# A change to a kernel

A Trainium2 kernel in Tile for eight cores. Each change is traced through the code before it is run; then its result is given, and at the end why.

## The inputs

From the reference program:

~~~python
kernel_name = 'mk_sandwich_d2_jaxref_r4_d745db'
~~~

The reference program's inputs, by name, type and shape, before any split over the cores:

~~~text
L0_attn_x: bfloat16 [4, 1024, 256]
L0_attn_wq: bfloat16 [256, 256]
L0_attn_bq: bfloat16 [256]
L0_attn_wk: bfloat16 [256, 256]
L0_attn_bk: bfloat16 [256]
L0_attn_wv: bfloat16 [256, 256]
L0_attn_bv: bfloat16 [256]
L0_attn_wo: bfloat16 [256, 256]
L0_attn_bo: bfloat16 [256]
L0_ffn_sg_w: bfloat16 [512, 256]
L0_ffn_su_w: bfloat16 [512, 256]
L0_ffn_sd_w: bfloat16 [256, 512]
L0_ffn_router_w: bfloat16 [8, 256]
L0_ffn_routing_bias: bfloat16 [8]
L0_ffn_wg: bfloat16 [8, 512, 256]
L0_ffn_wu: bfloat16 [8, 512, 256]
L0_ffn_wd: bfloat16 [8, 256, 512]
L1_attn_Wq: bfloat16 [256, 256]
L1_attn_bq: bfloat16 [256]
L1_attn_Wk: bfloat16 [256, 64]
L1_attn_bk: bfloat16 [64]
L1_attn_Wv: bfloat16 [256, 64]
L1_attn_bv: bfloat16 [64]
L1_attn_Wo: bfloat16 [256, 256]
L1_attn_bo: bfloat16 [256]
L1_ffn_gate_w: bfloat16 [8, 256]
L1_ffn_W1: bfloat16 [8, 384, 256]
L1_ffn_W2: bfloat16 [8, 256, 192]
L1_ffn_Ws1: bfloat16 [768, 256]
L1_ffn_Ws2: bfloat16 [256, 384]
~~~

## The kernel

This version passes the check below. Parts that the changes do not touch are left out, as marked.

~~~python
import concourse.bass as bass
import concourse.tile as tile
from concourse import mybir
from concourse.masks import make_identity
BF = mybir.dt.bfloat16
F32 = mybir.dt.float32
ALU = mybir.AluOpType
ACT = mybir.ActivationFunctionType
AX = mybir.AxisListType
RG = [list(range(8))]
SHIFT = 160.0
def input_shard_spec():
    r8 = ("core_a", "core_b", "hbm")
    r4 = ("core_a", "core_b")
    return {
        "L0_attn_x": (None, r8, None),
        "L0_ffn_wg": (r8, None, None),
        "L0_ffn_wu": (r8, None, None),
        "L0_ffn_wd": (r8, None, None),
        "L0_ffn_sg_w": (r4, "hbm"),
        "L0_ffn_su_w": (r4, "hbm"),
        "L0_ffn_sd_w": ("hbm", r4),
# ... lines 23 to 25 left out
def kernel(tc, ins, outs):
    nc = tc.nc
    out = outs[0]
    with tc.sbuf_pool(name="cst", bufs=1) as cst, tc.sbuf_pool(name="wk", bufs=2) as wk, tc.sbuf_pool(
        name="wk3", bufs=3
    ) as wk3, tc.psum_pool(name="psc", bufs=2) as psc, tc.psum_pool(name="pgen", bufs=2) as pgen, tc.psum_pool(
        name="pacc", bufs=1
    ) as pacc, tc.psum_pool(name="pav", bufs=1) as pav:
        def ct(shape, dt, name):
            return cst.tile(shape, dt, name=name)
        with tc.manual_schedule():
            emit(tc, nc, ins, out, cst, wk, wk3, psc, pgen, pacc, pav)
def emit(tc, nc, ins, out, cst, wk, wk3, psc, pgen, pacc, pav):
    def ct(shape, dt, name):
        return cst.tile(shape, dt, name=name)
    kp = "(k p) n -> p k n"
    DMA = nc.sync.dma_start
    x0 = ct([128, 4, 256], BF, "x0")
    wkv = ct([128, 2, 512], BF, "wkv")
    bkvr = ct([1, 512], BF, "bkvr")
    bqr = ct([1, 256], BF, "bqr")
    bor = ct([1, 256], BF, "bor")
# ... lines 48 to 58 left out
    sgu = ct([128, 3, 128], BF, "sgu")
    wg = ct([128, 4, 256], BF, "wg")
    wu = ct([128, 4, 256], BF, "wu")
    wd = ct([128, 2, 512], BF, "wd")
# ... lines 63 to 95 left out
    ident = ct([128, 128], BF, "ident")
    make_identity(nc, ident[:])
    ones = ct([1, 512], BF, "ones")
# ... lines 99 to 109 left out
    wo0f = ct([128, 2, 256], F32, "wo0f")
    wq1 = ct([128, 2, 4, 4, 32], BF, "wq1")
    wk1 = ct([128, 2, 4, 32], BF, "wk1")
    def gen(dt=F32, n=512):
        return pgen.tile([128, n], dt, name="gen")
    def sct():
        return psc.tile([128, 1024], F32, name="sc")
    def transp(dst, src, np_=128):
        nc.tensor.transpose(dst, src, ident[0:np_, 0:np_])
    def copy(act, o, s):
        if act:
            nc.scalar.copy(o, s)
        else:
            nc.vector.tensor_copy(o, s)
    def stats(src):
        st = wk3.tile([128, 6], F32, name="st")
        mv = wk3.tile([128, 2], F32, name="mv")
        ve = wk3.tile([128, 1], F32, name="ve")
        rs = wk3.tile([128, 1], F32, name="rs")
        nc.vector.bn_stats(st[:], src)
        nc.vector.bn_aggr(mv[:], st[:])
        nc.gpsimd.tensor_scalar(ve[:], mv[:, 1:2], 1e-5, 1.0, ALU.add, ALU.mult)
        nc.gpsimd.tensor_tensor(rs[:], ve[:], nhalf[:], ALU.pow)
        return mv, rs
    def ln_tile(dst, src, mv, rs):
        nc.vector.tensor_scalar(dst, src, mv[:, 0:1], rs[:], ALU.subtract, ALU.mult)
    def drain(g):
        for _ in g:
            pass
    def seq(*gs):
        for g in gs:
            yield from g
    def weave(main, side, ratio):
        acc = 0.0
        live = True
        for _ in main:
            acc += ratio
            while live and acc >= 1:
                acc -= 1
                live = next(side, "end") != "end"
            yield
        yield from side
    xT0 = ct([128, 2, 512], BF, "xT0")
    kvc = ct([128, 4, 2, 17], F32, "kvc")
    qT0 = ct([128, 2, 512], F32, "qT0")
    xn0 = [wk3.tile([128, 256], BF, name="xn") for _ in range(2)]
    ln0 = [stats(x0[:, b, :]) for b in range(3)]
    def l0_in(b):
        if b == 1:
            ln0.append(stats(x0[:, 3, :]))
        xn = wk3.tile([128, 256], BF, name="xn")
        ln_tile(xn[:], x0[:, b, :], *ln0[b])
        tp = gen(BF, 1024)
        for kk in range(2):
            transp(tp[:, kk * 128 : kk * 128 + 128], xn[:, kk * 128 : kk * 128 + 128])
        nc.scalar.copy(
            xT0[:, :, b * 128 : b * 128 + 128], tp[:, 0:256].rearrange("p (k t) -> p k t", k=2)
        )
    def l0_kv(b):
        ps = sct()
        for kk in range(2):
            nc.tensor.matmul(
                ps[:, 0:512], xT0[:, kk, b * 128 : b * 128 + 128], wkv[:, kk, :], start=kk == 0, stop=False
            )
        nc.tensor.matmul(ps[:, 0:512], ones[:, 0:128], bkvr[:], start=False, stop=True)
        kf = wk.tile([128, 256], BF, name="kf")
        vf = wk.tile([128, 2, 129], BF, name="vf")
        mn = wk.tile([128, 256], F32, name="mn")
        ex = wk.tile([128, 256], F32, name="ex")
        nc.gpsimd.memset(vf[:, :, 128:129], 1.0)
        nc.scalar.activation(mn[:], ps[:, 0:256], ACT.Relu, scale=-1.0)
        nc.scalar.activation(ex[:], mn[:], ACT.Exp, scale=-1.0)
        nc.scalar.copy(vf[:, :, 0:128], ps[:, 256:512].rearrange("p (j n) -> p j n", j=2))
        nc.vector.scalar_tensor_tensor(kf[:], ps[:, 0:256], 0.0, ex[:], ALU.max, ALU.add)
        return ps, kf, vf
    def l0_state(b, ps, kf, vf):
        for j in range(2):
            nc.tensor.matmul(
                ps[:, 512 + j * 129 : 641 + j * 129],
                kf[:, j * 128 : j * 128 + 128],
                vf[:, j, :],
                start=j == 0,
                stop=True,
                skip_group_check=True,
            )
        tm = wk.tile([128, 2, 8, 16], F32, name="tm")
        p3 = ps[:, 512:770].rearrange("p (j n) -> p j n", j=2)
        nc.vector.tensor_tensor(
            tm[:],
            p3[:, :, 0:128].rearrange("p j (h e) -> p j h e", e=16),
            mask[:].unsqueeze(1).unsqueeze(3).to_broadcast([128, 2, 8, 16]),
            ALU.mult,
        )
        nc.vector.reduce_sum(kvc[:, b, :, 0:16], tm[:].rearrange("p j h e -> p j e h"), axis=AX.X)
        nc.vector.tensor_copy(kvc[:, b, :, 16], p3[:, :, 128])
    def l0_q(j):
        ps = gen()
        js = slice(j * 128, j * 128 + 128)
        for kk in range(2):
            nc.tensor.matmul(ps[:], wq0[:, kk, js], xT0[:, kk, :], start=kk == 0, stop=False)
        nc.tensor.matmul(ps[:], bqr[:, js], ones[:], start=False, stop=True)
        mq = wk.tile([128, 512], F32, name="wb")
        eq = wk.tile([128, 512], F32, name="wb1")
        nc.scalar.activation(mq[:], ps[:], ACT.Relu, scale=-1.0)
        nc.scalar.activation(eq[:], mq[:], ACT.Exp, scale=-1.0)
        nc.vector.scalar_tensor_tensor(qT0[:, j, :], ps[:], 0.0, eq[:], ALU.max, ALU.add)
    l0_in(0)
    l0_in(1)
    held = None
    for b in range(4):
        cur = l0_kv(b)
        if b + 2 < 4:
            l0_in(b + 2)
        if held:
            l0_state(b - 1, *held)
        held = cur
    l0_state(3, *held)
    kva = ct([128, 8, 136], F32, "evl")
    with tc.collective(replica_groups=RG, shared_outs=[kva[:]], sems=1) as cc:
        (rsem,) = cc.sems
        inc = cc.remote_dma_broadcast_einops(
            kva[:], kvc[:].rearrange("p b j e -> p (b j e)"), remote_sem=rsem, repeat="R p f -> S p R f"
        )
        cc.wait_inc(rsem, inc, acquire=[kva[:]])
    mysh = ct([128, 384], BF, "mysh")
    evsh = ct([128, 8, 384], BF, "evsh")
    myw = [ct([128, 768], BF, "myw%d" % i) for i in range(4)]
    evw = [ct([128, 8, 768], BF, "evw%d" % i) for i in range(4)]
    myl = ct([128, 1280], BF, "myl")
    def gather(dst, src):
        with tc.collective(replica_groups=RG, shared_outs=[dst[:]], sems=1) as cc:
            (rsem,) = cc.sems
            inc = cc.remote_dma_broadcast_einops(dst[:], src[:], remote_sem=rsem, repeat="R p f -> S p R f")
            cc.wait_inc(rsem, inc, acquire=[dst[:]])
    def w0_share():
        ps = gen(BF, 1024)
        for a in range(3):
            transp(ps[:, a * 128 : a * 128 + 128], sgu[:, a, :])
        nc.scalar.copy(mysh[:, 0:128], ps[:, 0:128])
        nc.scalar.mul(mysh[:, 128:256], ps[:, 128:256], 0.5)
        nc.scalar.copy(mysh[:, 256:384], ps[:, 256:384])
    def w0_expert(i):
        ps = gen(BF, 1024)
        for kk in range(2):
            ks = slice(kk * 128, kk * 128 + 128)
            transp(ps[:, kk * 128 : kk * 128 + 128], wg[:, i, ks])
            transp(ps[:, 256 + kk * 128 : 384 + kk * 128], wu[:, i, ks])
            transp(ps[:, 512 + kk * 128 : 640 + kk * 128], wd[:, kk, i * 128 : i * 128 + 128])
        copy(i % 2 == 0, myw[i][:], ps[:, 0:768])
    l0_q(0)
    w0_share()
    l0_q(1)
    for i in range(4):
        w0_expert(i)
    with tc.collective(
        replica_groups=RG, shared_outs=[evsh[:]] + [e[:] for e in evw], sems=5
    ) as cc:
        incs = []
        for k, (d, s) in enumerate([(evsh, mysh)] + list(zip(evw, myw))):
# ... lines 269 to 275 left out
    rwT = ct([128, 2, 8], F32, "rwT")
    gwT = ct([128, 2, 8], F32, "gwT")
    ps = gen(BF, 1024)
    for kk in range(2):
        ks = slice(kk * 128, kk * 128 + 128)
        transp(ps[:, kk * 8 : kk * 8 + 8], rw[:, ks], 8)
        transp(ps[:, 16 + kk * 8 : 24 + kk * 8], gw[:, ks], 8)
    nc.scalar.copy(rwT[:].rearrange("p k e -> p (k e)"), ps[:, 0:16])
    nc.scalar.copy(gwT[:].rearrange("p k e -> p (k e)"), ps[:, 16:32])
    nc.scalar.copy(wo0f[:], wo0[:])
    xr = ct([128, 4, 256], F32, "xr")
    xT = ct([128, 2, 512], BF, "xT")
    def chain(b, src, xin, rT, lg_of, act):
        mv1, rs1 = stats(src)
        yield
        t = wk.tile([128, 256], F32, name="ct")
        nmr = wk.tile([128, 1], F32, name="nmr")
        nc.vector.scalar_tensor_tensor(t[:], src, rs1[:], xin, ALU.mult, ALU.add)
        nc.vector.scalar_tensor_tensor(nmr[:], mv1[:, 0:1], -1.0, rs1[:], ALU.mult, ALU.mult)
        mv2, rs2 = stats(t[:])
        nc.gpsimd.tensor_scalar(xr[:, b, :], t[:], 1.0, nmr[:], ALU.mult, ALU.add)
        yield
        bt = slice(b * 128, b * 128 + 128)
        if rT is None:
            xf = wk.tile([128, 256], BF, name="xfb")
            ln_tile(xf[:], t[:], mv2, rs2)
            yield
            ps = gen(BF, 1024)
            for kk in range(2):
                transp(ps[:, kk * 128 : kk * 128 + 128], xf[:, kk * 128 : kk * 128 + 128])
            copy(act, xT[:, :, bt], ps[:, 0:256].rearrange("p (k t) -> p k t", k=2))
            yield
            return
        xf = wk.tile([128, 256], F32, name="xf")
        ln_tile(xf[:], t[:], mv2, rs2)
        yield
        ps = gen()
        for kk in range(2):
            nc.tensor.transpose(ps[:, kk * 128 : kk * 128 + 128], xf[:, kk * 128 : kk * 128 + 128], identf[:])
        xTf = wk.tile([128, 2, 128], F32, name="tm")
        nc.vector.tensor_copy(xTf[:], ps[:, 0:256].rearrange("p (k t) -> p k t", k=2))
        nc.gpsimd.tensor_copy(xT[:, :, bt], xTf[:])
        yield
        ps = gen()
        for kk in range(2):
            nc.tensor.matmul(ps[:, 0:8], xTf[:, kk, :], rT[:, kk, :], start=kk == 0, stop=kk == 1)
        yield from lg_of(b, ps[:, 0:8])
    xw, wbs = {}, {}
    wts0 = [ct([128, 8], BF, "wts%d" % b) for b in range(4)]
    def bcast_w(dst, lhs, act):
        n = len(lhs)
        for q in range(0, n, 4):
            m = min(4, n - q)
            ps = gen()
            for k in range(m):
                nc.tensor.matmul(
                    ps[:, k * 128 : k * 128 + 128], lhs[q + k], ident[:], start=k == 0, stop=True, skip_group_check=True
                )
            copy(act, dst[:, q : q + m, :].rearrange("p e t -> p (e t)"), ps[:, 0 : m * 128])
            yield
    def small(n, dt=F32):
        return wk.tile([128, 8], dt, name=n)
    def route0(act):
        def f(b, lp):
            lg, th, pr, pm, m8 = small("lg"), small("th8"), small("pr"), small("pm"), small("m8")
            sm = wk.tile([128, 1], F32, name="sm")
            wts = wts0[b]
            nc.vector.tensor_tensor(lg[:], lp, rb[:], ALU.add)
            nc.scalar.activation(th[:], lg[:], ACT.Tanh, scale=0.5)
            nc.vector.max(m8[:], lg[:])
            yield
            nc.vector.tensor_scalar(pr[:], th[:], 1.0, None, ALU.add)
            nc.vector.scalar_tensor_tensor(pm[:], lg[:], m8[:, 1:2], pr[:], ALU.is_ge, ALU.mult)
            nc.vector.reduce_sum(sm[:], pm[:], axis=AX.X)
            nc.vector.reciprocal(sm[:], sm[:])
            nc.vector.tensor_scalar(wts[:], pm[:], sm[:], 0.5, ALU.mult, ALU.mult)
            yield
        return f
    def scale_x(b, act):
        wb = wk.tile([128, 8, 128], BF, name="wb")
        yield from bcast_w(wb, [wts0[b][:, e : e + 1].to_broadcast([128, 128]) for e in range(8)], act)
        xw[b] = wk.tile([128, 8, 2, 128], BF, name="xw")
        for e in range(8):
            nc.gpsimd.tensor_tensor(
                xw[b][:, e, :, :],
                xT[:, :, b * 128 : b * 128 + 128],
                wb[:, e : e + 1, :].to_broadcast([128, 2, 128]),
                ALU.mult,
            )
            if e % 2:
                yield
    def route1(act):
        def f(b, lp):
            lg, pr, pm, m8, nm = small("lg"), small("pr"), small("pm"), small("m8"), small("th8")
            sm = wk.tile([128, 1], F32, name="sm")
            wts = small("wts", BF)
            nc.vector.tensor_copy(lg[:], lp)
            nc.vector.max(m8[:], lg[:])
            nc.vector.tensor_scalar(nm[:], lg[:], m8[:, 0:1], None, ALU.subtract)
            nc.scalar.activation(pr[:], nm[:], ACT.Exp)
            yield
            nc.vector.reduce_sum(sm[:], pr[:], axis=AX.X)
            nc.vector.scalar_tensor_tensor(pm[:], lg[:], m8[:, 1:2], pr[:], ALU.is_ge, ALU.mult)
            nc.vector.reciprocal(sm[:], sm[:])
            nc.vector.tensor_scalar(wts[:], pm[:], sm[:], 0.5, ALU.mult, ALU.mult)
            wr = wk.tile([128, 8, 64], BF, name="wr")
            nc.gpsimd.tensor_copy(wr[:], wts[:].unsqueeze(2).to_broadcast([128, 8, 64]))
            yield
            lhs = []
            for p in range(4):
                for k in range(2):
                    lhs.append(wts[:, 2 * p + k : 2 * p + k + 1].to_broadcast([128, 128]))
                lhs.append(wr[:, 2 * p : 2 * p + 2, :].rearrange("p a c -> p (a c)"))
            wbs[b] = wk.tile([128, 12, 128], BF, name="wb1")
            yield from bcast_w(wbs[b], lhs, act)
        return f
    def ffn(units, silu, tiles, acc):
        n = len(units)
        hs = {}
        def gu(t):
            gl, ul, sc, _ = units[t]
            w = len(gl) * 128
            ps = tiles(t)
            first = True
            for side, lst in ((0, gl), (1, ul)):
                for s, (l0, l1, r0, r1) in enumerate(lst):
                    o = ps[:, side * w + s * 128 : side * w + s * 128 + 128]
                    nc.tensor.matmul(o, l0, r0, start=first, stop=False, skip_group_check=True)
                    nc.tensor.matmul(o, l1, r1, start=False, stop=True, skip_group_check=True)
                    first = False
            aa = wk3.tile([128, 256], BF, name="aa")
            hh = wk3.tile([128, 256], BF, name="hh")
            if silu:
                nc.scalar.activation(aa[:, 0:w], ps[:, 0:w], ACT.Silu)
            else:
                th = wk3.tile([128, 256], BF, name="th")
                nc.scalar.activation(th[:, 0:w], ps[:, 0:w], ACT.Tanh, scale=0.5)
                nc.vector.scalar_tensor_tensor(aa[:, 0:w], th[:, 0:w], 1.0, ps[:, 0:w], ALU.add, ALU.mult)
            if sc is not None:
                nc.gpsimd.tensor_tensor(aa[:, 0:w], aa[:, 0:w], sc, ALU.mult)
            if silu:
                nc.vector.scalar_tensor_tensor(hh[:, 0:w], aa[:, 0:w], 2.0, ps[:, w : 2 * w], ALU.mult, ALU.mult)
            else:
                nc.vector.tensor_tensor(hh[:, 0:w], aa[:, 0:w], ps[:, w : 2 * w], ALU.mult)
            hs[t] = hh
        def down(t):
            ds = units[t][3]
            hh = hs.pop(t)
            for s, d in enumerate(ds):
                nc.tensor.matmul(
                    acc[:],
                    hh[:, s * 128 : s * 128 + 128],
                    d,
                    start=(t == 0 and s == 0),
                    stop=(t == n - 1 and s == len(ds) - 1),
                    skip_group_check=True,
                )
        gu(0)
        yield
        for t in range(1, n):
            gu(t)
            if t >= 2:
                down(t - 2)
            yield
        down(n - 2)
        yield
        down(n - 1)
    def gen_tiles(t):
        return gen()
    def mix_tiles(t):
        return gen() if t % 2 else sct()
    accs = {}
    def ffn0(b, silu, tiles):
        bt = slice(b * 128, b * 128 + 128)
        x0r = (xT[:, 0, bt], xT[:, 1, bt])
        units = []
        for ip in range(2):
            g, u, d = [], [], []
            for i in (2 * ip, 2 * ip + 1):
                g.append((evsh[:, 2 * i, 0:128], evsh[:, 2 * i + 1, 0:128]) + x0r)
                u.append((evsh[:, 2 * i, 128:256], evsh[:, 2 * i + 1, 128:256]) + x0r)
                d.append(evsh[:, 2 * i : 2 * i + 2, 256:384])
            units.append((g, u, None, d))
        for ip in range(2):
            for e in range(8):
                xe = (xw[b][:, e, 0, :], xw[b][:, e, 1, :])
                g, u, d = [], [], []
                for i in (2 * ip, 2 * ip + 1):
                    W = evw[i]
                    g.append((W[:, e, 0:128], W[:, e, 128:256]) + x0r)
                    u.append((W[:, e, 256:384], W[:, e, 384:512]) + xe)
                    d.append(W[:, e, 512:768])
                units.append((g, u, None, d))
        accs[b] = pacc.tile([128, 256], F32, name="acc")
        yield from ffn(units, silu, tiles, accs[b])
    KV = ct([128, 8, 136], F32, "KV")
    def l0_out(b, act):
        kvs = wk.tile([128, 2, 17], F32, name="kvs")
# ... lines 474 to 489 left out
            ALU.mult,
        )
        yield
        ps = sct()
        for j in range(2):
            nc.tensor.matmul(
                ps[:, j * 136 : j * 136 + 136],
                qT0[:, j, b * 128 : b * 128 + 128],
# ... lines 498 to 503 left out
        zz = wk.tile([128, 2, 8], F32, name="zz")
        z = wk.tile([128, 2, 8], F32, name="z")
# ... lines 506 to 508 left out
        att = wk.tile([128, 256], F32, name="mn")
# ... lines 510 to 516 left out
        tp = gen()
        for j in range(2):
            nc.tensor.transpose(tp[:, j * 128 : j * 128 + 128], att[:, j * 128 : j * 128 + 128], identf[:])
        aT = wk.tile([128, 256], F32, name="ex")
        copy(act, aT[:], tp[:, 0:256])
        yield
        for j in range(2):
            nc.tensor.matmul(ps[:, 512:768], aT[:, j * 128 : j * 128 + 128], wo0f[:, j, :], start=j == 0, stop=False)
        nc.tensor.matmul(ps[:, 512:768], ones[:, 0:128], bor[:], start=False, stop=True)
        yield
        yield from chain(b, ps[:, 512:768], x0[:, b, :], rwT, route0(act), act)
    bq1T = ct([128, 4], F32, "bq1T")
    bk1T = ct([128, 1], F32, "bk1T")
    s4 = ct([128, 4, 256], F32, "s4")
    kve, q1 = {}, {}
    def att_setup():
        nc.gpsimd.memset(wq1[:], 0.0)
        nc.gpsimd.memset(wk1[:], 0.0)
        for kk in range(2):
            nc.gpsimd.tensor_copy(
                wq1[:, kk, :, :, 0:16], wq1r[:, kk, :].rearrange("p (h g d) -> p g h d", h=4, g=4)
            )
            nc.gpsimd.tensor_copy(wk1[:, kk, :, 0:16], wk1r[:, kk, :].rearrange("p (h d) -> p h d", h=4))
        ps = gen(BF, 1024)
        transp(ps[:, 0:4], brq[:].rearrange("g h d -> g (h d)"), 4)
        transp(ps[:, 4:5], brk[:].rearrange("g h d -> g (h d)"), 1)
        nc.vector.tensor_copy(bq1T[:], ps[:, 0:4])
        nc.vector.tensor_copy(bk1T[:], ps[:, 4:5])
        yield
    def att_pre(b):
        bt = slice(b * 128, b * 128 + 128)
        kvm = wk.tile([128, 196], BF, name="kvm")
        kve[b] = wk.tile([128, 8, 196], BF, name="kve")
        q1[b] = wk.tile([128, 4, 128], BF, name="q1")
        nc.gpsimd.memset(kvm[:, 128:196], 1.0)
        ps = gen()
        for kk in range(2):
# ... lines 554 to 556 left out
        for kk in range(2):
# ... lines 558 to 567 left out
        ps = gen()
# ... lines 569 to 586 left out
    def att(b):
        av = avs[b] = pav.tile([128, 512], F32, name="av")
        ees = {}
        def score(t):
            c, hp = t // 2, t % 2
            ps = sct()
            for s in range(2):
                h = hp * 2 + s
                hs = slice(32 * h, 32 * h + 32)
                nc.tensor.matmul(
                    ps[:, s * 512 : s * 512 + 512],
                    kve[b][hs, c, 0:128],
                    q1[b][hs, :, :].rearrange("p g t -> p (g t)"),
                    start=True,
                    stop=True,
                )
            ees[t] = wk3.tile([128, 2, 4, 128], BF, name="ee")
            nc.scalar.activation(ees[t][:].rearrange("p s g t -> p (s g t)"), ps[:], ACT.Exp, scale=0.25)
        def value(t):
            c, hp = t // 2, t % 2
            ee = ees.pop(t)
            for s in range(2):
                h = hp * 2 + s
                for g in range(4):
                    o = (g * 4 + h) * 17
                    nc.tensor.matmul(
                        av[:, o : o + 17],
                        ee[:, s, g, :],
                        kve[b][:, c, 128 + 17 * h : 145 + 17 * h],
                        start=(t == 0 and s == 0 and g == 0),
                        stop=(c == 7),
                        skip_group_check=True,
                    )
        score(0)
# ... lines 621 to 627 left out
        av = avs[b]
        a3 = av[:, 0:272].rearrange("p (n e) -> p n e", e=17)
        rc = wk.tile([128, 16], F32, name="rc")
        nc.vector.reciprocal(rc[:], a3[:, :, 16])
        at = ats[b] = wk.tile([128, 256], BF, name="att")
# ... lines 633 to 635 left out
            rc[:].unsqueeze(2).to_broadcast([128, 16, 16]),
            ALU.mult,
        )
    def att_post(b, act):
        at = ats[b]
        tp = gen(BF, 1024)
        for j in range(2):
            transp(tp[:, j * 128 : j * 128 + 128], at[:, j * 128 : j * 128 + 128])
        aT = wk.tile([128, 256], BF, name="aT")
        copy(act, aT[:], tp[:, 0:256])
        yield
        po = gen()
        for j in range(2):
            nc.tensor.matmul(po[:, 0:256], aT[:, j * 128 : j * 128 + 128], wo1[:, j, :], start=j == 0, stop=j == 1)
        nc.vector.tensor_tensor(s4[:, b, :], po[:, 0:256], bo1[:], ALU.add)
        yield
        yield from chain(b, s4[:, b, :], xr[:, b, :], gwT, route1(act), act)
    evl = ct([128, 8, 1280], BF, "evl")
    w1 = ct([128, 3, 256], BF, "wg")
    w2 = ct([128, 2, 256], BF, "wu")
    ws1 = ct([128, 6, 256], BF, "ws1")
    ws2 = ct([128, 2, 384], BF, "wd")
# ... lines 658 to 668 left out
    def l1_weights():
        ps = gen(BF, 1024)
        for kk in range(2):
            ks = slice(kk * 128, kk * 128 + 128)
            o = kk * 128
            transp(ps[:, o : o + 128], w1[:, 0, ks])
            tb = 512 + kk * 128
            transp(ps[:, tb : tb + 128], w1[:, 1, ks])
            transp(ps[:, 256 + o : 384 + o], w1[:, 2, ks])
        nc.scalar.copy(myl[:, 0:256], ps[:, 0:256])
        yt = ps[:, 512:768].rearrange("p (k c) -> p k c", k=2)
        y2 = ps[:, 256:512].rearrange("p (k c) -> p k c", k=2)
        d0 = myl[:, 256:512].rearrange("p (k c) -> p k c", k=2)
        nc.scalar.copy(myl[:, 512:640].rearrange("p (k c) -> p k c", k=2), yt[:, :, 0:64])
        nc.scalar.copy(d0[:, :, 0:64], yt[:, :, 64:128])
        nc.scalar.copy(d0[:, :, 64:128], y2[:, :, 0:64])
        nc.scalar.copy(myl[:, 640:768].rearrange("p (k c) -> p k c", k=2), y2[:, :, 64:128])
        yield
        ps = gen(BF, 1024)
        for hh in range(2):
            transp(ps[:, hh * 128 : hh * 128 + 128], w2[:, hh, 0:128])
            transp(ps[:, 256 + hh * 128 : 384 + hh * 128], w2[:, hh, 128:256])
        nc.scalar.copy(myl[:, 768:1280], ps[:, 0:512])
        gather(evl, myl)
        yield
        for kk in range(2):
            ks = slice(kk * 128, kk * 128 + 128)
            ps = gen(BF, 1024)
            for m in range(6):
                transp(ps[:, m * 128 : m * 128 + 128], ws1[:, m, ks])
            nc.scalar.mul(s1T[:, kk, 0:384], ps[:, 0:384], 0.5)
            nc.scalar.copy(s1T[:, kk, 384:768], ps[:, 384:768])
            yield
        ps = gen(BF, 1024)
        for hh in range(2):
            for m in range(3):
                transp(ps[:, m * 256 + hh * 128 : m * 256 + hh * 128 + 128], ws2[:, hh, m * 128 : m * 128 + 128])
        nc.scalar.copy(s2T[:].rearrange("p m d -> p (m d)"), ps[:, 0:768])
        yield
    def l1_tails():
        for p in range(4):
            nc.gpsimd.tensor_copy(w2t[0:64, p, :], evl[0:64, 2 * p, 1024:1280])
            nc.gpsimd.tensor_copy(w2t[64:128, p, :], evl[64:128, 2 * p + 1, 1024:1280])
            nc.gpsimd.tensor_copy(tails[:, p // 2, p % 2, :, :], evl[:, :, 512 + p * 64 : 576 + p * 64])
            yield
    def ffn1(b, silu, tiles):
        bt = slice(b * 128, b * 128 + 128)
        xr0 = (xT[:, 0, bt], xT[:, 1, bt])
        wb = wbs[b]
        subs = []
        for m in range(3):
            ms = slice(m * 128, m * 128 + 128)
            gs = slice(384 + m * 128, 512 + m * 128)
            subs.append(((s1T[:, 0, gs], s1T[:, 1, gs]) + xr0, (s1T[:, 0, ms], s1T[:, 1, ms]) + xr0, s2T[:, m, :]))
        for p in range(4):
            for t in range(2):
                e = 2 * p + t
                subs.append(
                    (
                        (evl[:, e, 256:384], evl[:, e, 384:512]) + xr0,
                        (evl[:, e, 0:128], evl[:, e, 128:256]) + xr0,
                        evl[:, e, 768:1024],
                    )
                )
            pr = slice(2 * p, 2 * p + 2)
            subs.append(
                (
                    tuple(tails[:, 1, kk, pr, :].rearrange("p a c -> p (a c)") for kk in range(2)) + xr0,
                    tuple(tails[:, 0, kk, pr, :].rearrange("p a c -> p (a c)") for kk in range(2)) + xr0,
                    w2t[:, p, :],
                )
            )
        parts = [(0, 2), (2, 3)] + [(k, k + 2) for k in range(3, 15, 2)]
        units = []
        for a, z in parts:
            sc = None if a < 3 else wb[:, a - 3 : z - 3, :].rearrange("p a t -> p (a t)")
            s = subs[a:z]
            units.append(([k[0] for k in s], [k[1] for k in s], sc, [k[2] for k in s]))
        accs[b] = pacc.tile([128, 256], F32, name="acc")
        yield from ffn(units, silu, tiles, accs[b])
    def out_post(b):
        acc = accs[b]
        mv, rs = stats(acc[:])
        yield
        ys = wk.tile([128, 256], F32, name="ct")
        ob = wk.tile([128, 256], BF, name="ob")
        oall = ct([128, 8, 256], BF, "KV")
        ln_tile(ys[:], acc[:], mv, rs)
        nc.vector.tensor_tensor(ob[:], ys[:], xr[:, b, :], ALU.add)
        gather(oall, ob)
        yield
        DMA(out=out[b, :, :].rearrange("(r p) f -> p r f", p=128), in_=oall[:])
    def post0(b, act):
        yield from chain(b, accs[b][:], xr[:, b, :], None, None, act)
        yield from att_pre(b)
    l1_loads()
    drain(seq(l0_out(0, True), scale_x(0, True)))
    drain(
        weave(
            ffn0(0, True, gen_tiles),
            seq(l0_out(1, True), scale_x(1, True), att_setup(), l0_out(2, True), l0_out(3, True)),
            2.5,
        )
    )
    drain(weave(ffn0(1, True, mix_tiles), seq(post0(0, True), scale_x(2, True), l1_weights()), 1.0))
    drain(weave(att(0), weave(ffn0(2, False, gen_tiles), seq(post0(1, False), scale_x(3, False), l1_tails()), 1.0), 1.2))
    drain(weave(att(1), weave(ffn0(3, False, gen_tiles), seq(post0(2, False), att_post(0, False)), 1.0), 1.2))
    drain(weave(att(2), seq(weave(ffn1(0, False, gen_tiles), seq(post0(3, False), att_post(1, False)), 2.0), out_post(0)), 1.0))
    drain(
        weave(
            att(3),
            seq(
                weave(ffn1(1, False, gen_tiles), att_post(2, False), 2.0),
                out_post(1),
                ffn1(2, False, gen_tiles),
            ),
            1.0,
        )
    )
    drain(seq(weave(att_post(3, True), out_post(2), 0.5), ffn1(3, True, mix_tiles), out_post(3)))
~~~

## The check

Each version is built for the chip and then run in the instruction-level simulator with its race detector on. The run must end, and the outputs must be finite and agree with the reference within bounds. A version can fail by a data race, a semaphore race, a deadlock, NaN or inf, wrong values, a read of memory that it has not written, or a refusal by the build. The simulator fills memory that was never written with NaN and refuses most reads of bytes that still belong to an earlier tile. Tile gives a tile its slot at its first write; tiles of one tag take their slots in the order in which the code first writes them, while other ready work may be reordered; a deadlock over slots is found when the kernel is built.

## Change 1, to the kernel above

~~~diff
--- before.py
+++ after.py
@@ -28,14 +28,14 @@
     out = outs[0]
     with tc.sbuf_pool(name="cst", bufs=1) as cst, tc.sbuf_pool(name="wk", bufs=2) as wk, tc.sbuf_pool(
         name="wk3", bufs=3
-    ) as wk3, tc.psum_pool(name="psc", bufs=2) as psc, tc.psum_pool(name="pgen", bufs=2) as pgen, tc.psum_pool(
+    ) as wk3, tc.sbuf_pool(name="wk8", bufs=7) as wk8, tc.psum_pool(name="psc", bufs=1) as psc, tc.psum_pool(name="pgen", bufs=2) as pgen, tc.psum_pool(
         name="pacc", bufs=1
     ) as pacc, tc.psum_pool(name="pav", bufs=1) as pav:
         def ct(shape, dt, name):
             return cst.tile(shape, dt, name=name)
         with tc.manual_schedule():
-            emit(tc, nc, ins, out, cst, wk, wk3, psc, pgen, pacc, pav)
-def emit(tc, nc, ins, out, cst, wk, wk3, psc, pgen, pacc, pav):
+            emit(tc, nc, ins, out, cst, wk, wk3, wk8, psc, pgen, pacc, pav)
+def emit(tc, nc, ins, out, cst, wk, wk3, wk8, psc, pgen, pacc, pav):
     def ct(shape, dt, name):
         return cst.tile(shape, dt, name=name)
     kp = "(k p) n -> p k n"
@@ -112,8 +112,10 @@
     wk1 = ct([128, 2, 4, 32], BF, "wk1")
     def gen(dt=F32, n=512):
         return pgen.tile([128, n], dt, name="gen")
-    def sct():
-        return psc.tile([128, 1024], F32, name="sc")
+    big = psc.tile([128, 4, 512], F32, name="sc")
+    def hop(n):
+        for _ in range(n):
+            yield
     def transp(dst, src, np_=128):
         nc.tensor.transpose(dst, src, ident[0:np_, 0:np_])
     def copy(act, o, s):
@@ -139,61 +141,70 @@
     def seq(*gs):
         for g in gs:
             yield from g
-    def weave(main, side, ratio):
-        acc = 0.0
-        live = True
+    def par(main, *sides):
+        acc = [0.0] * len(sides)
+        live = [True] * len(sides)
         for _ in main:
-            acc += ratio
-            while live and acc >= 1:
-                acc -= 1
-                live = next(side, "end") != "end"
-            yield
-        yield from side
+            for k, (g, rate) in enumerate(sides):
+                acc[k] += rate
+                while live[k] and acc[k] >= 1:
+                    acc[k] -= 1
+                    live[k] = next(g, "end") != "end"
+            yield
+        gs = [g for (g, _), l in zip(sides, live) if l]
+        while gs:
+            gs = [g for g in gs if next(g, "end") != "end"]
+            yield
+    warm = gen()
+    for k in range(30):
+        nc.tensor.matmul(warm[:, 0:128], ident[:], ident[:], start=True, stop=True)
     xT0 = ct([128, 2, 512], BF, "xT0")
     kvc = ct([128, 4, 2, 17], F32, "kvc")
     qT0 = ct([128, 2, 512], F32, "qT0")
-    xn0 = [wk3.tile([128, 256], BF, name="xn") for _ in range(2)]
-    ln0 = [stats(x0[:, b, :]) for b in range(3)]
+    ln0 = [stats(x0[:, b, :]) for b in range(4)]
     def l0_in(b):
-        if b == 1:
-            ln0.append(stats(x0[:, 3, :]))
         xn = wk3.tile([128, 256], BF, name="xn")
         ln_tile(xn[:], x0[:, b, :], *ln0[b])
         tp = gen(BF, 1024)
         for kk in range(2):
             transp(tp[:, kk * 128 : kk * 128 + 128], xn[:, kk * 128 : kk * 128 + 128])
-        nc.scalar.copy(
-            xT0[:, :, b * 128 : b * 128 + 128], tp[:, 0:256].rearrange("p (k t) -> p k t", k=2)
-        )
-    def l0_kv(b):
-        ps = sct()
-        for kk in range(2):
-            nc.tensor.matmul(
-                ps[:, 0:512], xT0[:, kk, b * 128 : b * 128 + 128], wkv[:, kk, :], start=kk == 0, stop=False
-            )
-        nc.tensor.matmul(ps[:, 0:512], ones[:, 0:128], bkvr[:], start=False, stop=True)
-        kf = wk.tile([128, 256], BF, name="kf")
-        vf = wk.tile([128, 2, 129], BF, name="vf")
-        mn = wk.tile([128, 256], F32, name="mn")
-        ex = wk.tile([128, 256], F32, name="ex")
-        nc.gpsimd.memset(vf[:, :, 128:129], 1.0)
-        nc.scalar.activation(mn[:], ps[:, 0:256], ACT.Relu, scale=-1.0)
+        copy(
+            b % 2,
+            xT0[:, :, b * 128 : b * 128 + 128],
+            tp[:, 0:256].rearrange("p (k t) -> p k t", k=2),
+        )
+    def l0_kv(p):
+        for i in range(2):
+            b = 2 * p + i
+            for kk in range(2):
+                nc.tensor.matmul(
+                    big[:, b, :], xT0[:, kk, b * 128 : b * 128 + 128], wkv[:, kk, :], start=kk == 0, stop=False
+                )
+            nc.tensor.matmul(big[:, b, :], ones[:, 0:128], bkvr[:], start=False, stop=True)
+        bs = slice(2 * p, 2 * p + 2)
+        kf = wk.tile([128, 2, 256], BF, name="kf")
+        vf = wk.tile([128, 2, 2, 129], BF, name="vf")
+        mn = wk.tile([128, 2, 256], F32, name="wb")
+        ex = wk.tile([128, 2, 256], F32, name="wb1")
+        nc.gpsimd.memset(vf[:, :, :, 128:129], 1.0)
+        nc.scalar.activation(mn[:], big[:, bs, 0:256], ACT.Relu, scale=-1.0)
         nc.scalar.activation(ex[:], mn[:], ACT.Exp, scale=-1.0)
-        nc.scalar.copy(vf[:, :, 0:128], ps[:, 256:512].rearrange("p (j n) -> p j n", j=2))
-        nc.vector.scalar_tensor_tensor(kf[:], ps[:, 0:256], 0.0, ex[:], ALU.max, ALU.add)
-        return ps, kf, vf
-    def l0_state(b, ps, kf, vf):
+        nc.scalar.copy(vf[:, :, :, 0:128], big[:, bs, 256:512].rearrange("p b (j n) -> p b j n", j=2))
+        nc.vector.scalar_tensor_tensor(kf[:], big[:, bs, 0:256], 0.0, ex[:], ALU.max, ALU.add)
+        return kf, vf
+    def l0_state(b, kf, vf):
+        ps = gen()
         for j in range(2):
             nc.tensor.matmul(
-                ps[:, 512 + j * 129 : 641 + j * 129],
-                kf[:, j * 128 : j * 128 + 128],
-                vf[:, j, :],
+                ps[:, j * 129 : j * 129 + 129],
+                kf[:, b % 2, j * 128 : j * 128 + 128],
+                vf[:, b % 2, j, :],
                 start=j == 0,
                 stop=True,
                 skip_group_check=True,
             )
         tm = wk.tile([128, 2, 8, 16], F32, name="tm")
-        p3 = ps[:, 512:770].rearrange("p (j n) -> p j n", j=2)
+        p3 = ps[:, 0:258].rearrange("p (j n) -> p j n", j=2)
         nc.vector.tensor_tensor(
             tm[:],
             p3[:, :, 0:128].rearrange("p j (h e) -> p j h e", e=16),
@@ -202,6 +213,25 @@
         )
         nc.vector.reduce_sum(kvc[:, b, :, 0:16], tm[:].rearrange("p j h e -> p j e h"), axis=AX.X)
         nc.vector.tensor_copy(kvc[:, b, :, 16], p3[:, :, 128])
+    mysh = ct([128, 384], BF, "mysh")
+    evsh = ct([128, 8, 384], BF, "evsh")
+    myw = [ct([128, 768], BF, "myw%d" % i) for i in range(4)]
+    evw = [ct([128, 8, 768], BF, "evw%d" % i) for i in range(4)]
+    myl = ct([128, 1280], BF, "myl")
+    def w0_share():
+        ps = pacc.tile([128, 1024], BF, name="acc")
+        for k, a in enumerate((0, 2, 1)):
+            transp(ps[:, k * 128 : k * 128 + 128], sgu[:, a, :])
+        nc.scalar.copy(mysh[:, 0:256], ps[:, 0:256])
+        nc.scalar.mul(mysh[:, 256:384], ps[:, 256:384], 0.5)
+    def w0_expert(i):
+        ps = (pav if i % 2 == 0 else pacc).tile([128, 1024], BF, name="av" if i % 2 == 0 else "acc")
+        for kk in range(2):
+            ks = slice(kk * 128, kk * 128 + 128)
+            transp(ps[:, kk * 128 : kk * 128 + 128], wg[:, i, ks])
+            transp(ps[:, 256 + kk * 128 : 384 + kk * 128], wu[:, i, ks])
+            transp(ps[:, 512 + kk * 128 : 640 + kk * 128], wd[:, kk, i * 128 : i * 128 + 128])
+        copy(i % 2 == 0, myw[i][:], ps[:, 0:768])
     def l0_q(j):
         ps = gen()
         js = slice(j * 128, j * 128 + 128)
@@ -215,15 +245,16 @@
         nc.vector.scalar_tensor_tensor(qT0[:, j, :], ps[:], 0.0, eq[:], ALU.max, ALU.add)
     l0_in(0)
     l0_in(1)
-    held = None
-    for b in range(4):
-        cur = l0_kv(b)
-        if b + 2 < 4:
-            l0_in(b + 2)
-        if held:
-            l0_state(b - 1, *held)
-        held = cur
-    l0_state(3, *held)
+    l0_in(2)
+    l0_in(3)
+    kv0 = l0_kv(0)
+    kv1 = l0_kv(1)
+    w0_share()
+    l0_state(0, *kv0)
+    l0_state(1, *kv0)
+    w0_expert(0)
+    l0_state(2, *kv1)
+    l0_state(3, *kv1)
     kva = ct([128, 8, 136], F32, "evl")
     with tc.collective(replica_groups=RG, shared_outs=[kva[:]], sems=1) as cc:
         (rsem,) = cc.sems
@@ -231,36 +262,16 @@
             kva[:], kvc[:].rearrange("p b j e -> p (b j e)"), remote_sem=rsem, repeat="R p f -> S p R f"
         )
         cc.wait_inc(rsem, inc, acquire=[kva[:]])
-    mysh = ct([128, 384], BF, "mysh")
-    evsh = ct([128, 8, 384], BF, "evsh")
-    myw = [ct([128, 768], BF, "myw%d" % i) for i in range(4)]
-    evw = [ct([128, 8, 768], BF, "evw%d" % i) for i in range(4)]
-    myl = ct([128, 1280], BF, "myl")
     def gather(dst, src):
         with tc.collective(replica_groups=RG, shared_outs=[dst[:]], sems=1) as cc:
             (rsem,) = cc.sems
             inc = cc.remote_dma_broadcast_einops(dst[:], src[:], remote_sem=rsem, repeat="R p f -> S p R f")
             cc.wait_inc(rsem, inc, acquire=[dst[:]])
-    def w0_share():
-        ps = gen(BF, 1024)
-        for a in range(3):
-            transp(ps[:, a * 128 : a * 128 + 128], sgu[:, a, :])
-        nc.scalar.copy(mysh[:, 0:128], ps[:, 0:128])
-        nc.scalar.mul(mysh[:, 128:256], ps[:, 128:256], 0.5)
-        nc.scalar.copy(mysh[:, 256:384], ps[:, 256:384])
-    def w0_expert(i):
-        ps = gen(BF, 1024)
-        for kk in range(2):
-            ks = slice(kk * 128, kk * 128 + 128)
-            transp(ps[:, kk * 128 : kk * 128 + 128], wg[:, i, ks])
-            transp(ps[:, 256 + kk * 128 : 384 + kk * 128], wu[:, i, ks])
-            transp(ps[:, 512 + kk * 128 : 640 + kk * 128], wd[:, kk, i * 128 : i * 128 + 128])
-        copy(i % 2 == 0, myw[i][:], ps[:, 0:768])
     l0_q(0)
-    w0_share()
+    w0_expert(1)
     l0_q(1)
-    for i in range(4):
-        w0_expert(i)
+    w0_expert(2)
+    w0_expert(3)
     with tc.collective(
         replica_groups=RG, shared_outs=[evsh[:]] + [e[:] for e in evw], sems=5
     ) as cc:
@@ -285,37 +296,37 @@
     nc.scalar.copy(wo0f[:], wo0[:])
     xr = ct([128, 4, 256], F32, "xr")
     xT = ct([128, 2, 512], BF, "xT")
-    def chain(b, src, xin, rT, lg_of, act):
+    def chain(b, src, xin, rT, lg_of, act, lag):
         mv1, rs1 = stats(src)
-        yield
+        yield from hop(lag)
         t = wk.tile([128, 256], F32, name="ct")
         nmr = wk.tile([128, 1], F32, name="nmr")
         nc.vector.scalar_tensor_tensor(t[:], src, rs1[:], xin, ALU.mult, ALU.add)
         nc.vector.scalar_tensor_tensor(nmr[:], mv1[:, 0:1], -1.0, rs1[:], ALU.mult, ALU.mult)
         mv2, rs2 = stats(t[:])
         nc.gpsimd.tensor_scalar(xr[:, b, :], t[:], 1.0, nmr[:], ALU.mult, ALU.add)
-        yield
+        yield from hop(lag)
         bt = slice(b * 128, b * 128 + 128)
         if rT is None:
             xf = wk.tile([128, 256], BF, name="xfb")
             ln_tile(xf[:], t[:], mv2, rs2)
-            yield
+            yield from hop(lag)
             ps = gen(BF, 1024)
             for kk in range(2):
                 transp(ps[:, kk * 128 : kk * 128 + 128], xf[:, kk * 128 : kk * 128 + 128])
             copy(act, xT[:, :, bt], ps[:, 0:256].rearrange("p (k t) -> p k t", k=2))
-            yield
+            yield from hop(lag)
             return
         xf = wk.tile([128, 256], F32, name="xf")
         ln_tile(xf[:], t[:], mv2, rs2)
-        yield
+        yield from hop(lag)
         ps = gen()
         for kk in range(2):
             nc.tensor.transpose(ps[:, kk * 128 : kk * 128 + 128], xf[:, kk * 128 : kk * 128 + 128], identf[:])
         xTf = wk.tile([128, 2, 128], F32, name="tm")
         nc.vector.tensor_copy(xTf[:], ps[:, 0:256].rearrange("p (k t) -> p k t", k=2))
         nc.gpsimd.tensor_copy(xT[:, :, bt], xTf[:])
-        yield
+        yield from hop(lag)
         ps = gen()
         for kk in range(2):
             nc.tensor.matmul(ps[:, 0:8], xTf[:, kk, :], rT[:, kk, :], start=kk == 0, stop=kk == 1)
@@ -335,7 +346,7 @@
             yield
     def small(n, dt=F32):
         return wk.tile([128, 8], dt, name=n)
-    def route0(act):
+    def route0(act, lag=1):
         def f(b, lp):
             lg, th, pr, pm, m8 = small("lg"), small("th8"), small("pr"), small("pm"), small("m8")
             sm = wk.tile([128, 1], F32, name="sm")
@@ -343,7 +354,7 @@
             nc.vector.tensor_tensor(lg[:], lp, rb[:], ALU.add)
             nc.scalar.activation(th[:], lg[:], ACT.Tanh, scale=0.5)
             nc.vector.max(m8[:], lg[:])
-            yield
+            yield from hop(lag)
             nc.vector.tensor_scalar(pr[:], th[:], 1.0, None, ALU.add)
             nc.vector.scalar_tensor_tensor(pm[:], lg[:], m8[:, 1:2], pr[:], ALU.is_ge, ALU.mult)
             nc.vector.reduce_sum(sm[:], pm[:], axis=AX.X)
@@ -364,7 +375,7 @@
             )
             if e % 2:
                 yield
-    def route1(act):
+    def route1(act, lag):
         def f(b, lp):
             lg, pr, pm, m8, nm = small("lg"), small("pr"), small("pm"), small("m8"), small("th8")
             sm = wk.tile([128, 1], F32, name="sm")
@@ -373,14 +384,14 @@
             nc.vector.max(m8[:], lg[:])
             nc.vector.tensor_scalar(nm[:], lg[:], m8[:, 0:1], None, ALU.subtract)
             nc.scalar.activation(pr[:], nm[:], ACT.Exp)
-            yield
+            yield from hop(lag)
             nc.vector.reduce_sum(sm[:], pr[:], axis=AX.X)
             nc.vector.scalar_tensor_tensor(pm[:], lg[:], m8[:, 1:2], pr[:], ALU.is_ge, ALU.mult)
             nc.vector.reciprocal(sm[:], sm[:])
             nc.vector.tensor_scalar(wts[:], pm[:], sm[:], 0.5, ALU.mult, ALU.mult)
             wr = wk.tile([128, 8, 64], BF, name="wr")
             nc.gpsimd.tensor_copy(wr[:], wts[:].unsqueeze(2).to_broadcast([128, 8, 64]))
-            yield
+            yield from hop(lag)
             lhs = []
             for p in range(4):
                 for k in range(2):
@@ -404,7 +415,7 @@
                     nc.tensor.matmul(o, l1, r1, start=False, stop=True, skip_group_check=True)
                     first = False
             aa = wk3.tile([128, 256], BF, name="aa")
-            hh = wk3.tile([128, 256], BF, name="hh")
+            hh = wk8.tile([128, 256], BF, name="hh")
             if silu:
                 nc.scalar.activation(aa[:, 0:w], ps[:, 0:w], ACT.Silu)
             else:
@@ -430,20 +441,23 @@
                     stop=(t == n - 1 and s == len(ds) - 1),
                     skip_group_check=True,
                 )
-        gu(0)
-        yield
-        for t in range(1, n):
+        done = 0
+        for t in range(n):
             gu(t)
-            if t >= 2:
-                down(t - 2)
-            yield
-        down(n - 2)
-        yield
-        down(n - 1)
+            if t >= min(5, n - 2):
+                for _ in range(2):
+                    if done < t - 1:
+                        down(done)
+                        done += 1
+            yield
+        while done < n:
+            down(done)
+            done += 1
+            yield
     def gen_tiles(t):
         return gen()
     def mix_tiles(t):
-        return gen() if t % 2 else sct()
+        return big[:, t // 2 % 4, :] if t % 2 else gen()
     accs = {}
     def ffn0(b, silu, tiles):
         bt = slice(b * 128, b * 128 + 128)
@@ -453,8 +467,8 @@
             g, u, d = [], [], []
             for i in (2 * ip, 2 * ip + 1):
                 g.append((evsh[:, 2 * i, 0:128], evsh[:, 2 * i + 1, 0:128]) + x0r)
-                u.append((evsh[:, 2 * i, 128:256], evsh[:, 2 * i + 1, 128:256]) + x0r)
-                d.append(evsh[:, 2 * i : 2 * i + 2, 256:384])
+                u.append((evsh[:, 2 * i, 256:384], evsh[:, 2 * i + 1, 256:384]) + x0r)
+                d.append(evsh[:, 2 * i : 2 * i + 2, 128:256])
             units.append((g, u, None, d))
         for ip in range(2):
             for e in range(8):
@@ -490,7 +504,7 @@
             ALU.mult,
         )
         yield
-        ps = sct()
+        ps = big[:, b, :]
         for j in range(2):
             nc.tensor.matmul(
                 ps[:, j * 136 : j * 136 + 136],
@@ -521,10 +535,10 @@
         copy(act, aT[:], tp[:, 0:256])
         yield
         for j in range(2):
-            nc.tensor.matmul(ps[:, 512:768], aT[:, j * 128 : j * 128 + 128], wo0f[:, j, :], start=j == 0, stop=False)
-        nc.tensor.matmul(ps[:, 512:768], ones[:, 0:128], bor[:], start=False, stop=True)
-        yield
-        yield from chain(b, ps[:, 512:768], x0[:, b, :], rwT, route0(act), act)
+            nc.tensor.matmul(ps[:, 0:256], aT[:, j * 128 : j * 128 + 128], wo0f[:, j, :], start=j == 0, stop=False)
+        nc.tensor.matmul(ps[:, 0:256], ones[:, 0:128], bor[:], start=False, stop=True)
+        yield
+        yield from chain(b, ps[:, 0:256], x0[:, b, :], rwT, route0(act), act, 1)
     bq1T = ct([128, 4], F32, "bq1T")
     bk1T = ct([128, 1], F32, "bk1T")
     s4 = ct([128, 4, 256], F32, "s4")
@@ -543,7 +557,7 @@
         nc.vector.tensor_copy(bq1T[:], ps[:, 0:4])
         nc.vector.tensor_copy(bk1T[:], ps[:, 4:5])
         yield
-    def att_pre(b):
+    def att_pre(b, lag):
         bt = slice(b * 128, b * 128 + 128)
         kvm = wk.tile([128, 196], BF, name="kvm")
         kve[b] = wk.tile([128, 8, 196], BF, name="kve")
@@ -589,31 +603,30 @@
         ees = {}
         def score(t):
             c, hp = t // 2, t % 2
-            ps = sct()
-            for s in range(2):
-                h = hp * 2 + s
+            ps = big[:, :, hp * 256 : hp * 256 + 256]
+            for h in range(4):
                 hs = slice(32 * h, 32 * h + 32)
                 nc.tensor.matmul(
-                    ps[:, s * 512 : s * 512 + 512],
+                    ps[:, h, :],
                     kve[b][hs, c, 0:128],
-                    q1[b][hs, :, :].rearrange("p g t -> p (g t)"),
+                    q1[b][hs, 2 * hp : 2 * hp + 2, :].rearrange("p g t -> p (g t)"),
                     start=True,
                     stop=True,
+                    skip_group_check=True,
                 )
-            ees[t] = wk3.tile([128, 2, 4, 128], BF, name="ee")
-            nc.scalar.activation(ees[t][:].rearrange("p s g t -> p (s g t)"), ps[:], ACT.Exp, scale=0.25)
+            ees[t] = wk3.tile([128, 4, 2, 128], BF, name="ee")
+            nc.scalar.activation(ees[t][:].rearrange("p h g t -> p h (g t)"), ps, ACT.Exp, scale=0.25)
         def value(t):
             c, hp = t // 2, t % 2
             ee = ees.pop(t)
-            for s in range(2):
-                h = hp * 2 + s
-                for g in range(4):
-                    o = (g * 4 + h) * 17
+            for h in range(4):
+                for gi in range(2):
+                    o = ((2 * hp + gi) * 4 + h) * 17
                     nc.tensor.matmul(
                         av[:, o : o + 17],
-                        ee[:, s, g, :],
+                        ee[:, h, gi, :],
                         kve[b][:, c, 128 + 17 * h : 145 + 17 * h],
-                        start=(t == 0 and s == 0 and g == 0),
+                        start=(t == 0 and h == 0 and gi == 0),
                         stop=(c == 7),
                         skip_group_check=True,
                     )
@@ -636,20 +649,21 @@
             rc[:].unsqueeze(2).to_broadcast([128, 16, 16]),
             ALU.mult,
         )
-    def att_post(b, act):
+    def att_post(b, act, lag):
+        yield from hop(lag)
         at = ats[b]
         tp = gen(BF, 1024)
         for j in range(2):
             transp(tp[:, j * 128 : j * 128 + 128], at[:, j * 128 : j * 128 + 128])
         aT = wk.tile([128, 256], BF, name="aT")
         copy(act, aT[:], tp[:, 0:256])
-        yield
+        yield from hop(lag)
         po = gen()
         for j in range(2):
             nc.tensor.matmul(po[:, 0:256], aT[:, j * 128 : j * 128 + 128], wo1[:, j, :], start=j == 0, stop=j == 1)
         nc.vector.tensor_tensor(s4[:, b, :], po[:, 0:256], bo1[:], ALU.add)
         yield
-        yield from chain(b, s4[:, b, :], xr[:, b, :], gwT, route1(act), act)
+        yield from chain(b, s4[:, b, :], xr[:, b, :], gwT, route1(act, lag), act, lag)
     evl = ct([128, 8, 1280], BF, "evl")
     w1 = ct([128, 3, 256], BF, "wg")
     w2 = ct([128, 2, 256], BF, "wu")
@@ -676,7 +690,7 @@
             transp(ps[:, tb : tb + 128], w1[:, 1, ks])
             transp(ps[:, 256 + o : 384 + o], w1[:, 2, ks])
         nc.scalar.copy(myl[:, 0:256], ps[:, 0:256])
-        yt = ps[:, 512:768].rearrange("p (k c) -> p k c", k=2)
+        yt = ps[:, 0:256].rearrange("p (k c) -> p k c", k=2)
         y2 = ps[:, 256:512].rearrange("p (k c) -> p k c", k=2)
         d0 = myl[:, 256:512].rearrange("p (k c) -> p k c", k=2)
         nc.scalar.copy(myl[:, 512:640].rearrange("p (k c) -> p k c", k=2), yt[:, :, 0:64])
@@ -758,31 +772,39 @@
         gather(oall, ob)
         yield
         DMA(out=out[b, :, :].rearrange("(r p) f -> p r f", p=128), in_=oall[:])
-    def post0(b, act):
-        yield from chain(b, accs[b][:], xr[:, b, :], None, None, act)
-        yield from att_pre(b)
+    def post0(b, act, lag):
+        yield from hop(lag - 1)
+        yield from chain(b, accs[b][:], xr[:, b, :], None, None, act, lag)
+        yield from att_pre(b, lag)
     l1_loads()
-    drain(seq(l0_out(0, True), scale_x(0, True)))
+    drain(par(l0_out(0, True), (l0_out(1, True), 1)))
+    drain(scale_x(0, True))
     drain(
-        weave(
+        par(
             ffn0(0, True, gen_tiles),
-            seq(l0_out(1, True), scale_x(1, True), att_setup(), l0_out(2, True), l0_out(3, True)),
-            2.5,
+            (seq(par(l0_out(2, True), (l0_out(3, True), 1)), att_setup(), scale_x(1, True)), 1),
         )
     )
-    drain(weave(ffn0(1, True, mix_tiles), seq(post0(0, True), scale_x(2, True), l1_weights()), 1.0))
-    drain(weave(att(0), weave(ffn0(2, False, gen_tiles), seq(post0(1, False), scale_x(3, False), l1_tails()), 1.0), 1.2))
-    drain(weave(att(1), weave(ffn0(3, False, gen_tiles), seq(post0(2, False), att_post(0, False)), 1.0), 1.2))
-    drain(weave(att(2), seq(weave(ffn1(0, False, gen_tiles), seq(post0(3, False), att_post(1, False)), 2.0), out_post(0)), 1.0))
+    drain(par(ffn0(1, True, mix_tiles), (post0(0, True, 1), 1), (scale_x(2, True), 0.5), (l1_weights(), 0.4)))
     drain(
-        weave(
-            att(3),
-            seq(
-                weave(ffn1(1, False, gen_tiles), att_post(2, False), 2.0),
-                out_post(1),
-                ffn1(2, False, gen_tiles),
-            ),
-            1.0,
+        par(
+            att(0),
+            (ffn0(2, False, gen_tiles), 1.2),
+            (post0(1, False, 2), 1),
+            (scale_x(3, False), 0.5),
+            (l1_tails(), 0.25),
         )
     )
-    drain(seq(weave(att_post(3, True), out_post(2), 0.5), ffn1(3, True, mix_tiles), out_post(3)))
+    drain(par(att(1), (ffn0(3, False, gen_tiles), 1.2), (post0(2, False, 2), 1), (att_post(0, False, 2), 1.3)))
+    drain(
+        par(
+            att(2),
+            (post0(3, False, 2), 1),
+            (att_post(1, False, 2), 1.3),
+            (seq(ffn1(0, False, gen_tiles), out_post(0)), 0.7),
+        )
+    )
+    drain(par(att(3), (att_post(2, False, 2), 1.3), (seq(ffn1(1, False, gen_tiles), out_post(1)), 0.7)))
+    drain(par(att_post(3, True, 1), (ffn1(2, False, gen_tiles), 0.7)))
+    drain(par(ffn1(3, True, mix_tiles), (out_post(2), 0.5)))
+    drain(out_post(3))
~~~

### Trace

1. The diff, hunk by hunk.
- Pools: `wk8` added with 7 slots; `psc` goes to `bufs=1`.
- `sct()` is replaced by one tile `big` [128, 4, 512] F32; `hop` added.
- `weave` becomes `par`; 30 `warm` matmuls are added; `ln0` takes four stats at once.
- `l0_kv` works on pairs, with `mn`/`ex` under tags `wb`/`wb1`; `l0_state` uses `gen()`.
- `w0_share`/`w0_expert` move to `pacc`/`pav`; columns of `mysh` are permuted.
- `chain`, `route0`, `route1`, `att_post`, `att_pre` gain `lag`.
- `ffn` defers `down`, with `hh` in `wk8`; `mix_tiles` slices `big`.
- `ffn0` column slices for shared weights change.
- `l0_out` uses `big[:, b, :]`, columns 0:256 for the projection.
- `score`/`value` loop over four heads and two groups.
- `l1_weights`: `yt` moves from `ps[:, 512:768]` to `ps[:, 0:256]`.
- The phase drains are rewritten with `par`.

2. PSUM space. `big` is 4*512*4 = 8192 bytes, four banks, once; before it was two tiles of 4096 bytes. With `pgen` 2, `pacc` 1 and `pav` 1, the sum is 8 banks of 8. In SBUF, `hh` goes from 3 to 7 slots of 512 bytes, `kf` and `vf` double, about 4 KiB in all; the total cannot be formed because allocations are left out.

3. Layer-0 start. Does `l0_kv` keep its groups apart? Trip p=0 writes banks 0 and 1, p=1 banks 2 and 3, each opened with `start=kk == 0` and closed by the bias matmul. `kf` and `vf` have two slots and two live tiles, `kv0` and `kv1`. `l0_state(3, *kv1)` indexes `b % 2` = 1, the right half. Its `gen()` columns 0:258 fit a bank, and the second j has start False on columns whose bits the first cleared, so it overwrites. `warm` reads only `ident`, already written, and is never read. Closed.

4. Does the permuted `mysh` still match? `enumerate((0, 2, 1))` puts a=0 at 0:128, a=2 at 128:256, a=1 at 256:384, and the 0.5 falls on 256:384. `ffn0` now takes up weights from 256:384 and down from 128:256. Before, a=1 with 0.5 was up and a=2 was down. It matches.

5. `pacc` and `pav` with one slot each. Shares and experts 1 and 3 take `acc`, experts 0 and 2 take `av`; each is evacuated by its own copy or mul immediately after. The tiles are 1024 BF, one bank. No hold across a later allocation.

6. Can deferred `down` exhaust `hh`? For n=18, threshold min(5, 16)=5: at t=5 tiles 0..5 are live, 6 of 7; then `down(0)`, `down(1)`. At t=6, 2..6 are live; two more go. Middle trips hold about three. For n=8 the threshold is min(5, 6)=5, the same. Only one ffn runs in each `par`. Closed. The group opens with t=0, s=0 and downs still run in order.

7. Could the next acc be written before the old one's readers are issued, with one slot? The first `down` comes at the sixth `next` of ffn. At rate 1.2 that is no earlier than main step 5. `post0(b, ., 2)` takes `hop(1)`, stats at its second `next`, and the `t[:]` read of `src` at its fourth, so step 4. For the last phase, `out_post(2)` at 0.5 does its `ln_tile` at step 4, against `down(0)` at step 6. For `ffn0(1)` the reads fall on steps 1 and 2. No cycle over `acc`.

8. `wk` and `wk3` tags with parallel chains. Two `l0_out` run together on two-slot tags, one live tile each. In `att(2)`, `post0(3)` takes stats on steps 2 and 4 and reads `mv2` at step 6; `att_post(1)` at 1.3 starts stats at its sixth `next`, step 5, takes `ct` at step 7. Three `mv` slots and two `ct` slots suffice. `wbs` and `xw` each keep two live.

9. Does `big` collide between users? In the `mix_tiles` run odd t takes banks 0, 1, 2, 3, 0 and `l0_out` has ended; attention has ended before `ffn1(3)`. In `l0_out`, 2*136 = 272 columns are read before the projection rewrites 0:256 of the same bank, since the projection consumes `aT` derived from them; part of that function is left out, but the data chain orders it.

10. Attention. `score(t)` writes head h into bank h, columns `hp * 256`, so the `score` matmuls put only one row tile into one bank; the Trainium skill's PSUM page warns of different row tiles in one bank, and within `score` they differ by bank. The other half of a bank may be under the ScalarE `Exp` read; both belong to tile `big`, so the dependency tracker orders PE writes against that read. `ee[:, h, gi, :]` with o = ((2*hp+gi)*4+h)*17 equals the old (g*4+h)*17. Start is set once at t=0, h=0, gi=0; other columns find clear bits and overwrite. Part of `att` is left out.

11. `l1_weights`. Who writes what `yt` reads? For kk=0: `transp(ps[:, o : o + 128], w1[:, 0, ks])` fills 0:128, `tb = 512 + kk * 128` puts `w1[:, 1, ks]` in 512:640, and `w1[:, 2, ks]` goes to 256:384. For kk=1: 128:256, 640:768, 384:512. So 0:256 holds the transposes of w1[0], 256:512 those of w1[2], 512:768 those of w1[1].

12. The new `yt = ps[:, 0:256]` therefore reads w1[0] again. Is there a matching move of the transposes? `tb` is an unchanged line, and the diff leaves the loading of `w1` alone. So columns 512:768 are written and never read. `myl[:, 0:256]` holds w1[0]; `myl[:, 512:640]` gets the first 64 columns per k of w1[0] instead of w1[1]; `d0[:, :, 0:64]` gets its last 64.

13. Where does it go? `gather(evl, myl)` spreads it to all cores. `ffn1` reads `evl[:, e, 256:384]` and `evl[:, e, 384:512]` as one side for every expert, half of whose columns are now w1[0]; of what `l1_tails` copies into `tails`, 512:640 is from the same wrong source. A third of each routed expert's first-layer weights is replaced by another third. All values are finite and written, so nothing traps. The result reaches `acc` and, normalised by `ln_tile` in `out_post`, the output at unit scale.

14. Ranking: the read of the wrong PSUM columns is certain on every schedule. No race, deadlock or unwritten read was found ahead of it; left-out lines keep a small doubt. The forecast is that the run ends with finite outputs that disagree with the reference.

Verdict before the run: it gives wrong values (chance of passing: 3 in 100).

### Result

The version deadlocked.

~~~text
concourse.bass_interp.DeadlockException: Deadlock detected!
Tile mv_251 (needed by I-255, InstBNStatsAggregate from kernel.py::132) is waiting for a slot of tag 'mv' (without tag= or offset=, a tile's tag is its name) of pool 'wk3' (bufs=3); all of that tag's slots are held by mv_227, mv_235, mv_243.
Tile wg_446 (needed by I-454, InstDMACopy from kernel.py::677) is waiting for a slot of tag 'wg' (without tag= or offset=, a tile's tag is its name) of pool 'cst' (bufs=1); all of that tag's slots are held by wg_138.
If the tiles on a line above must be live at the same time, raise bufs= for their tag or give some of them another tag.
Core 0, ins I-256, InstTensorScalarPtr from kernel.py::133 deadlocked waiting for instruction I-255, InstBNStatsAggregate from kernel.py::132 to complete in instruction I-256
Core 0, ins I-257, InstTensorTensor from kernel.py::134 deadlocked waiting for instruction I-256, InstTensorScalarPtr from kernel.py::133 to complete in instruction I-257
Core 0, ins I-270, InstTensorScalarPtr from kernel.py::137 deadlocked waiting for instruction I-255, InstBNStatsAggregate from kernel.py::132 to start in instruction I-270
Core 0, ins I-272, InstMatmult from kernel.py::120 deadlocked waiting for instruction I-270, InstTensorScalarPtr from kernel.py::137 to complete in instruction I-272
Core 0, ins I-273, InstMatmult from kernel.py::120 deadlocked waiting for instruction I-270, InstTensorScalarPtr from kernel.py::137 to complete in instruction I-273
Core 0, ins I-273, InstMatmult from kernel.py::120 deadlocked waiting for instruction I-272, InstMatmult from kernel.py::120 to start in instruction I-273
Core 0, ins I-274, InstTensorCopy from kernel.py::125 deadlocked waiting for instruction I-272, InstMatmult from kernel.py::120 to complete in instruction I-274
Core 0, ins I-274, InstTensorCopy from kernel.py::125 deadlocked waiting for instruction I-273, InstMatmult from kernel.py::120 to complete in instruction I-274
[cut]
~~~

## Trying a fix

The first tile line says mv_251, needed by I-255, finds all three mv slots of wk3 held. The change's ln0 runs stats for b in range(4) before l0_in(0); each returned mv and rs lives until its ln_tile. The fourth bn_aggr therefore waits for the first ln_tile, later in the same Vector order. Formerly the fourth stats came after it. rs has the same shortage. wg_446 is likely stalled behind this, since w0_expert, the reader of wg_138, comes later; the message is cut. Four slots are needed for mv and rs; the change's seven-slot wk8 keeps all four stats ahead. Separately, trace steps 11 to 13 hold: yt must read 512:768, where tb puts w1[:, 1, ks], so that line is mended too.

~~~diff
--- before.py
+++ after.py
@@ -126,7 +126,7 @@
     def stats(src):
         st = wk3.tile([128, 6], F32, name="st")
-        mv = wk3.tile([128, 2], F32, name="mv")
+        mv = wk8.tile([128, 2], F32, name="mv")
         ve = wk3.tile([128, 1], F32, name="ve")
-        rs = wk3.tile([128, 1], F32, name="rs")
+        rs = wk8.tile([128, 1], F32, name="rs")
         nc.vector.bn_stats(st[:], src)
         nc.vector.bn_aggr(mv[:], st[:])
@@ -691,5 +691,5 @@
             transp(ps[:, 256 + o : 384 + o], w1[:, 2, ks])
         nc.scalar.copy(myl[:, 0:256], ps[:, 0:256])
-        yt = ps[:, 0:256].rearrange("p (k c) -> p k c", k=2)
+        yt = ps[:, 512:768].rearrange("p (k c) -> p k c", k=2)
         y2 = ps[:, 256:512].rearrange("p (k c) -> p k c", k=2)
         d0 = myl[:, 256:512].rearrange("p (k c) -> p k c", k=2)
~~~

Four live pairs fit seven slots, so the first ln_tile is reached and the queue moves on. Four more slots for each of two tags, padded to 32 bytes, add 256 bytes per partition; the SBUF total cannot be formed from the printed lines, but this is small. The yt line restores the columns that the transposes write. The remaining risk is a second slot cycle in left-out parts of l0_out or att_pre under the new par interleaving. Chance of passing: 82 in 100.

The patched version passed the check.

The patched version passed, so nothing beyond the faults that its lines mend failed the check; it was not run on a chip. This cures the fault: four statistics still precede `ln_tile`, for some SBUF. "Four slots are needed for mv and rs" is too strong: the fourth `rs` write is on `nc.gpsimd`, which `ln_tile(0)` on `nc.vector` does not wait for, so three `rs` slots close no cycle. Neither the `rs` nor the `yt` line was tested alone.

## Why change 1 failed

A slot that can be freed only by an instruction behind the waiting one on the same engine is never freed. The rule applies here because the kernel sits under `tc.manual_schedule()`, and the message says that I-270, from `ln_tile`, waits for I-255 "to start".

Before the change, three statistics were taken and `l0_in(1)` appended the fourth, when `l0_in(0)` had already issued its `ln_tile`.

The second fault's rule is that a view must name the columns that its producers filled: `tb = 512 + kk * 128` was unchanged, and `yt` had read 512:768 before.

On a chip. The build stops while the instructions are being ordered, so no program exists and nothing reaches a chip.

The trace in hindsight. Step 1 listed "`ln0` takes four stats at once", but step 3, on the layer-0 start, never counted them; it checked only banks, `kf`/`vf` and `warm`. Step 8 counted `mv` only for the `att(2)` phase and concluded "Three `mv` slots and two `ct` slots suffice". Step 14 then found no deadlock, and its forecast that the run ends with wrong outputs was false. The printed lines `name="wk3", bufs=3`, `range(4)` and the removed `if b == 1:` with its `ln0.append(...)` were enough to find it.

Steps 11 to 13 read the code correctly. Their fault could not be met first, because the build stops earlier. The patched version goes back to `ps[:, 512:768]`; the wrong values themselves were not run.

To carry over. When a change hoists allocating calls ahead of their readers under a manual schedule, count the live tiles of every tag in the hoisted loop against `bufs`, and check whether the instruction that frees a slot stands behind the one that needs it on the same engine, or waits for one that does.
